# A change to a kernel

A Trainium2 kernel in raw Bass. Each change is traced through the code before it is run; then its result is given, and at the end why.

## The inputs

The reference program's inputs, by name, type and shape:

~~~text
x: float32 [4, 1024, 256]
ctx_1024: float32 [4, 77, 256]
L0_attn_Wq: float32 [256, 256]
L0_attn_Wk: float32 [256, 256]
L0_attn_Wv: float32 [256, 256]
L0_attn_Wb: float32 [256, 4]
L0_attn_conv_q_w: float32 [256, 4]
L0_attn_conv_k_w: float32 [256, 4]
L0_attn_conv_v_w: float32 [256, 4]
L0_attn_local_w: float32 [256, 7]
L0_attn_mid_w: float32 [256, 25]
L0_attn_r_w1: float32 [312, 624]
L0_attn_r_b1: float32 [624]
L0_attn_r_w2: float32 [624, 16]
L0_attn_r_b2: float32 [16]
L0_attn_mix_w: float32 [4, 64]
L0_attn_onorm_w: float32 [64]
L0_attn_Wo: float32 [256, 256]
L0_xattn_wq: float32 [256, 256]
L0_xattn_wk: float32 [256, 256]
L0_xattn_wv: float32 [256, 256]
L0_xattn_wo: float32 [256, 256]
L0_xattn_rel_bias: float32 [32, 16]
L0_ffn_w1: float32 [1024, 256]
L0_ffn_b1: float32 [1024]
L0_ffn_w2: float32 [256, 1024]
L0_ffn_b2: float32 [256]
L1_attn_k: float32 [2048, 256]
L1_attn_v: float32 [2048, 256]
L1_xattn_g_norm: float32 [256]
L1_xattn_null_kv: float32 [2, 64]
L1_xattn_Wq: float32 [256, 1024]
L1_xattn_Wkv: float32 [256, 2048]
L1_xattn_q_scale: float32 [64]
L1_xattn_k_scale: float32 [64]
L1_xattn_Wout: float32 [1024, 256]
L1_xattn_g_out: float32 [256]
L1_ffn_signatures_raw: float32 [64, 256]
L1_ffn_knot_values: float32 [8]
L1_ffn_temperature: float32 [1]
L1_ffn_compress_w1: float32 [256, 64]
L1_ffn_compress_b1: float32 [64]
L1_ffn_compress_w2: float32 [64, 2]
L1_ffn_compress_b2: float32 [2]
L1_ffn_spline_w1: float32 [64, 2, 16]
L1_ffn_spline_b1: float32 [64, 16]
L1_ffn_spline_w2: float32 [64, 16, 1]
L1_ffn_spline_b2: float32 [64, 1]
L1_ffn_directions: float32 [64, 256]
L1_ffn_norm_gamma: float32 [256]
L1_ffn_norm_beta: float32 [256]
L1_ffn_output_scale: float32 [1]
~~~

## The kernel

This version passes the check below. Parts that the changes do not touch are left out, as marked.

~~~python
from contextlib import ExitStack
import numpy as np
import concourse.bass as bass
from concourse import mybir
F32 = mybir.dt.float32
BF16 = mybir.dt.bfloat16
I32 = mybir.dt.int32
ALU = mybir.AluOpType
ACT = mybir.ActivationFunctionType
X = mybir.AxisListType.X
P = 128
NB = 4
D = 256
ND = D // P
L = 1024
NT = L // P
G = NB * P
H = 4
DH = D // H
NOUT = 4
KQ = 4
KL = 7
KM = 25
HV = KM - 1
PT = 12
NF = 2 * NOUT + 6
RH = 2 * (D + NF * H)
RM = 125
RC = -(-RH // RM)
MEM = 77
XH = 16
XD = D // XH
YD = 64
YI = XH * YD
YC = YI // P
MN = MEM + 1
HB = 4
NBK = 32
FF = 1024
FC = FF // P
BANK = 2048
BC = BANK // P
NTL = 64
NCL = 8
TPC = NTL // NCL
CH = 64
GR = 16
NK = 8
NS = NCL + NTL
TAB = 3 * GR + GR + 1 + D
EPS = 1e-5
ROUND = 1.5 * 2.0 ** 23
LEVELS = [2, 4, 8, 16, 32, 64]
BROW = MEM - 1 + L
class Steps:
    def __init__(self, eng, own, counts):
        self.eng, self.own, self.counts, self.past = eng, own, counts, []
    def __call__(self, ins, signal=None, lag=0):
        s = signal or self.own
        k = s.name
        self.counts[k] = self.counts.get(k, 0) + 1
        ins.then_inc(s, 1)
        self.past.append((s, self.counts[k]))
        if len(self.past) > lag:
            self.eng.wait_ge(*self.past[-1 - lag])
def bc(ap, n):
    return ap.unsqueeze(len(ap.shape)).broadcast_to(list(ap.shape) + [n])
def rows(ap, n):
    p, m = ap.shape
    return ap.unsqueeze(1).broadcast_to([p, n, m])
def rsqrt(eng, do, out, v, half, tmp):
    do(eng.tensor_scalar(half, v, -0.5, None, ALU.mult), lag=1)
    do(eng.tensor_scalar(out.bitcast(I32), v.bitcast(I32), -0.5, float(0x5F3759DF), ALU.mult, ALU.add))
    for _ in range(3):
        do(eng.tensor_tensor(tmp, out, out, ALU.mult))
        do(eng.tensor_tensor(tmp, tmp, half, ALU.mult))
        do(eng.scalar_tensor_tensor(out, tmp, 1.5, out, ALU.add, ALU.mult))
def decoder(nc, A, out, upto):
    ctx = ExitStack()
    with ctx:
        def sb(name, shape, dt=F32, c=ctx):
            return c.enter_context(nc.sbuf_tensor(name, shape, dt))
        def sem(name):
            return ctx.enter_context(nc.semaphore(name))
        PS = ctx.enter_context(nc.psum_tensor("PS", [P, 8, 512], F32))
        biasrow = nc.dram_tensor("biasrow", (XH, BROW), F32).ap()
        counts = {}
        ident = sb("ident", [P, P])
        identb = sb("identb", [P, P], BF16)
        maskU = sb("maskU", [P, P])
        maskI = sb("maskI", [P, P])
        mask1 = sb("mask1", [P, P])
        pairs = sb("pairs", [P, 6, P // 2], I32)
        twohead = sb("twohead", [P, 2])
        wqkv = sb("wqkv", [P, ND, 3 * D])
        wbeta = sb("wbeta", [P, ND, H])
        convw = sb("convw", [P, 3 * ND, KQ])
        localw = sb("localw", [P, ND, KL])
        midw = sb("midw", [P, ND, KM])
        rw1 = sb("rw1", [P, ND, RH])
        rw1f = sb("rw1f", [NF * H, RH])
        rb1 = sb("rb1", [RM, RC])
        rw2 = sb("rw2", [RM, RC, H * NOUT])
        rb2 = sb("rb2", [P, H * NOUT])
        mixw = sb("mixw", [P, D])
        onormw = sb("onormw", [P, D])
        wo0 = sb("wo0", [P, ND, D])
        xwq = sb("xwq", [P, ND, D])
        xwo = sb("xwo", [P, ND, D])
        xk = sb("xk", [P, ND, NB, 2, MEM])
        xv = sb("xv", [MEM, NB, D])
        f1 = sb("f1", [P, ND, FF], BF16)
        f2 = sb("f2", [P, FC, D], BF16)
        fb1 = sb("fb1", [P, FF])
        fb2 = sb("fb2", [P, D])
        finv = sb("finv", [P, 2])
        gram = sb("gram", [P, ND, D])
        ywq = sb("ywq", [P, ND, YI])
        yk = sb("yk", [P, YC, NB, MN])
        yv = sb("yv", [MN, NB, YI])
        ywo = sb("ywo", [P, YC, D])
        ygo = sb("ygo", [P, D])
        sigT = sb("sigT", [P, ND, NS])
        cw1 = sb("cw1", [P, ND, CH])
        cb1 = sb("cb1", [CH, 1])
        cw2 = sb("cw2", [CH, 2])
        cb2 = sb("cb2", [P, 2])
        knots = sb("knots", [P, NK])
        kdiff = sb("kdiff", [P, NK])
        table = sb("table", [NTL, TAB])
        firsts = sb("firsts", [P, NCL])
        ntemp = sb("ntemp", [P, 1])
        oscale = sb("oscale", [P, 1])
        gam = sb("gam", [P, D])
        bet = sb("bet", [P, D])
        hist = sb("hist", [P, 3 * ND, NB, KQ - 1])
        vh = sb("vh", [P, ND, NB, HV + P])
        S = sb("S", [P, NB, 2, P])
        xa = sb("xa", [P, NB, D])
        xb = sb("xb", [P, NB, D])
        xT = sb("xT", [P, ND, G])
        stat = sb("stat", [P, 3, 32])
        bst = sb("bst", [P, NB, 6])
        mv = sb("mv", [P, NB, 2])
        rstd = sb("rstd", [P, NB])
        pool_step, act_step, dve_step = sem("pool_step"), sem("act_step"), sem("dve_step")
        set_pool, set_act, set_dve = sem("set_pool"), sem("set_act"), sem("set_dve")
        loaded, init_done = sem("loaded"), sem("init_done")
        loop_sems = [pool_step, act_step, dve_step]
        def lsem(name):
            s = sem(name)
            loop_sems.append(s)
            return s
        def chunks(a):
            return a.rearrange("(c p) n -> p c n", p=P)
        def row(name, n, parts=P):
            return A[name].rearrange("(a n) -> a n", a=1).broadcast_to([parts, n])
        load_list = [
            (ident[:, :], A["c_ident"]), (maskU[:, :], A["c_maskU"]), (maskI[:, :], A["c_maskI"]),
            (mask1[:, :], A["c_mask1"]), (pairs[:, :, :], A["c_pairs"]), (twohead[:, :], A["c_twohead"]),
            (firsts[:, :], A["c_firsts"]),
            (wbeta[:, :, :], chunks(A["L0_attn_Wb"])),
            (convw[:, 0:2, :], chunks(A["L0_attn_conv_q_w"])), (convw[:, 2:4, :], chunks(A["L0_attn_conv_k_w"])),
            (convw[:, 4:6, :], chunks(A["L0_attn_conv_v_w"])),
            (localw[:, :, :], chunks(A["L0_attn_local_w"])), (midw[:, :, :], chunks(A["L0_attn_mid_w"])),
            (rw1[:, :, :], chunks(A["L0_attn_r_w1"][0:D, :])), (rw1f[:, :], A["L0_attn_r_w1"][D:, :]),
            (rw2[0:RM, 0:RC - 1, :], A["L0_attn_r_w2"][0:RM * (RC - 1), :].rearrange("(c p) n -> p c n", p=RM)),
            (rw2[0:RH - RM * (RC - 1), RC - 1, :], A["L0_attn_r_w2"][RM * (RC - 1):RH, :]),
            (rb1[0:RM, 0:RC - 1], A["L0_attn_r_b1"][0:RM * (RC - 1)].rearrange("(c p) -> p c", p=RM)),
            (rb1[0:RH - RM * (RC - 1), RC - 1:RC], A["L0_attn_r_b1"][RM * (RC - 1):RH].rearrange("(p a) -> p a", a=1)),
            (rb2[:, :], row("L0_attn_r_b2", H * NOUT)),
            (mixw[:, :], A["L0_attn_mix_w"].rearrange("(a h) d -> a (h d)", a=1).broadcast_to([P, D])),
            (wo0[:, :, :], chunks(A["L0_attn_Wo"])),
            (xwq[:, :, :], chunks(A["L0_xattn_wq"])), (xwo[:, :, :], chunks(A["L0_xattn_wo"])),
            (fb1[:, :], row("L0_ffn_b1", FF)), (fb2[:, :], row("L0_ffn_b2", D)),
            (ywq[:, :, :], chunks(A["L1_xattn_Wq"])), (ywo[:, :, :], chunks(A["L1_xattn_Wout"])),
            (ygo[:, :], row("L1_xattn_g_out", D)),
            (cw1[:, :, :], chunks(A["L1_ffn_compress_w1"])),
            (cb1[:, :], A["L1_ffn_compress_b1"].rearrange("(p a) -> p a", a=1)),
            (cw2[:, :], A["L1_ffn_compress_w2"]), (cb2[:, :], row("L1_ffn_compress_b2", 2)),
            (knots[:, :], row("L1_ffn_knot_values", NK)), (ntemp[:, :], row("L1_ffn_temperature", 1)),
            (oscale[:, :], row("L1_ffn_output_scale", 1)),
            (table[:, 0:2 * GR], A["L1_ffn_spline_w1"].rearrange("t i g -> t (i g)")),
            (table[:, 2 * GR:3 * GR], A["L1_ffn_spline_b1"]),
            (table[:, 3 * GR:4 * GR], A["L1_ffn_spline_w2"].rearrange("t g a -> t (g a)")),
            (table[:, 4 * GR:4 * GR + 1], A["L1_ffn_spline_b2"]),
            (table[:, 4 * GR + 1:4 * GR + 1 + D], A["L1_ffn_directions"]),
            (gam[:, :], row("L1_ffn_norm_gamma", D)), (bet[:, :], row("L1_ffn_norm_beta", D)),
        ]
        load_list += [(wqkv[:, :, i * D:(i + 1) * D], chunks(A[n])) for i, n in
                      enumerate(("L0_attn_Wq", "L0_attn_Wk", "L0_attn_Wv"))]
        load_list += [(onormw[:, h * DH:(h + 1) * DH], row("L0_attn_onorm_w", DH)) for h in range(H)]
        s1 = ExitStack()
        with s1:
            def tb(name, shape, dt=F32):
                return sb(name, shape, dt, s1)
            ctok = tb("ctok", [MEM, NB, D])
            cT = tb("cT", [P, ND, NB * MEM])
            xwkv = tb("xwkv", [P, ND, 2 * D])
            headmask = tb("headmask", [P, 2])
            ywkv = tb("ywkv", [P, ND, 2 * YI])
            ktok = tb("ktok", [MN, NB, YI])
            ksq = tb("ksq", [MN, YI])
            kss = tb("kss", [MN, 4, XH * NB])
            qks = tb("qks", [P, 2])
            gn = tb("gn", [P, ND])
            onehot = tb("onehot", [NBK, BROW])
            relb = tb("relb", [NBK, XH])
            browsb = tb("browsb", [XH, BROW])
            tmp_loads = [
                (ctok[:, :, :], A["ctx_rev"].rearrange("b m d -> m b d")),
                (xwkv[:, :, 0:D], chunks(A["L0_xattn_wk"])), (xwkv[:, :, D:2 * D], chunks(A["L0_xattn_wv"])),
                (headmask[:, :], A["c_headmask"]), (ywkv[:, :, :], chunks(A["L1_xattn_Wkv"])),
                (gn[:, :], A["L1_xattn_g_norm"].rearrange("(c p) -> p c", p=P)),
                (onehot[:, :], A["c_onehot"]), (relb[:, :], A["L0_xattn_rel_bias"]),
            ]
            tmp_loads += [(qks[k * YD:(k + 1) * YD, j:j + 1], A[n].rearrange("(p a) -> p a", a=1))
                          for k in range(2) for j, n in enumerate(("L1_xattn_q_scale", "L1_xattn_k_scale"))]
            tmp_loads += [(kv[MEM:MN, :, :].rearrange("p b (h d) -> p (b h) d", d=YD), rows(A["L1_xattn_null_kv"][j:j + 1, :], NB * XH))
                          for j, kv in enumerate((ktok, yv))]
# ... lines 221 to 227 left out
                def _(sp):
                    for n, (dst, src) in enumerate(all_loads):
                        if n % 2 == 0:
                            sp.dma_start(dst, src, allow_slow_non_contiguous=True).then_inc(loaded, 16)
                    sp.wait_ge(b_c, 3)
                    sp.dma_start(biasrow[:, :], browsb[:, :]).then_inc(b_out, 16)
                    sp.wait_ge(b_out, 16)
# ... lines 235 to 271 left out
                def _(act):
                    for n, (dst, src) in enumerate(all_loads):
                        if n % 2:
                            act.dma_start(dst, src, allow_slow_non_contiguous=True).then_inc(loaded, 16)
                    do = Steps(act, set_act, counts)
                    act.wait_ge(b_p, 1)
                    for n in range(3):
                        w = min(512, BROW - n * 512)
                        do(act.activation(browsb[:, n * 512:n * 512 + w], PS[0:XH, 4 + n, 0:w], ACT.Copy), b_c)
# ... lines 281 to 322 left out
            def tb(name, shape, dt=F32):
                return sb(name, shape, dt, s2)
# ... lines 325 to 341 left out
                def _(sp):
                    for dst, src in loads2:
                        sp.dma_start(dst, src).then_inc(loaded2, 16)
                @block.tensor
                def _(pe):
                    pe.wait_ge(loaded2, 16 * len(loads2))
                    for o in range(ND):
                        for n in range(BC):
                            m = pe.matmul(PS[:, o, 0:D], bkt[:, n, o * P:(o + 1) * P], bkt[:, n, :], start=n == 0, stop=n == BC - 1)
                    m.then_inc(gr_p, 1)
                    pe.wait_ge(ws_p, 1)
                    pe.matmul(PS[:, 2, 0:2], ones[:, :], wsum[:, :], start=True, stop=True).then_inc(ws_r, 1)
# ... lines 354 to 401 left out
            def __init__(self, name, src, dst, bank):
                self.src, self.dst, self.bank = src, dst, bank
                self.made, self.ready = lsem(name + "_turned"), lsem(name + "_T_ready")
# ... lines 405 to 409 left out
            def act(self, act, do):
                act.wait_ge(self.made, 1)
                do(act.activation(self.dst[:, 0, :], PS[:, self.bank, :], ACT.Copy), self.ready)
# ... lines 413 to 417 left out
        def load_x(sp, t):
            for b in range(NB):
                sp.dma_start(xa[:, b, :], A["x"][b, bass.ds(t * P, P), :]).then_inc(x_in, 16)
        def body(t):
            delta_attention(t)
            if upto >= 2:
                cross_attention0(t)
            if upto >= 3:
                ternary_ffn()
            if upto >= 4:
                bank_attention()
            if upto >= 5:
                cross_attention1()
            if upto >= 6:
                spline_ffn(t)
        def delta_attention(t):
            st = ExitStack()
            with st:
                def tb(name, shape, dt=F32):
                    return sb(name, shape, dt, st)
                qkT = tb("qkT", [P, 2 * ND, G])
                beta = tb("beta", [P, NB, H])
                nbeta = tb("nbeta", [P, NB, H])
                O4 = tb("O4", [P, NB, NOUT, D])
                sA = ExitStack()
                with sA:
                    acc = sb("acc", [P, 3 * ND, G], F32, sA)
                    raw = sb("raw", [P, 3 * ND, NB, KQ - 1 + P], F32, sA)
                    proj, copied, convd = lsem("proj"), lsem("proj_copied"), lsem("conv_done")
                    turn = Turn("x_group", xa, xT, 6)
                    with nc.Block() as block:
                        @block.tensor
                        def _(pe):
                            turn.pe(pe)
                            pe.wait_ge(turn.ready, 2)
                            for o in range(3 * ND):
                                for c in range(ND):
                                    m = pe.matmul(PS[:, o, :], wqkv[:, c, o * P:(o + 1) * P], xT[:, c, :], start=c == 0, stop=c == ND - 1)
                                m.then_inc(proj, 1)
                            for b in range(NB):
                                for c in range(ND):
                                    m = pe.matmul(PS[:, 6, b * H:(b + 1) * H], xT[:, c, b * P:(b + 1) * P], wbeta[:, c, :], start=c == 0, stop=c == ND - 1)
                            m.then_inc(proj, 1)
                        @block.scalar
                        def _(act):
                            do = Steps(act, act_step, counts)
                            turn.act(act, do)
                            def silu(o):
                                act.wait_ge(convd, o + 1)
                                src = acc[:, o, :]
                                if o < 2 * ND:
                                    do(act.activation(qkT[:, o, :], src, ACT.Silu))
                                else:
                                    do(act.activation(vh[:, o - 2 * ND, :, HV:HV + P], src.rearrange("p (b l) -> p b l", b=NB), ACT.Silu))
                            for o in range(3 * ND):
                                act.wait_ge(proj, o + 1)
                                do(act.activation(raw[:, o, :, KQ - 1:KQ - 1 + P], PS[:, o, :].rearrange("p (b l) -> p b l", b=NB), ACT.Copy), copied)
                                if o >= 2:
                                    silu(o - 2)
                            for o in range(3 * ND - 2, 3 * ND):
                                silu(o)
                            act.wait_ge(proj, 3 * ND + 1)
                            do(act.activation(beta[:, :, :].rearrange("p b h -> p (b h)"), PS[:, 6, 0:NB * H], ACT.Tanh, scale=0.5), copied)
                        @block.vector
                        def _(dve):
                            do = Steps(dve, dve_step, counts)
                            do(dve.tensor_copy(raw[:, :, :, 0:KQ - 1], hist[:, :, :, :]))
                            turn.dve(dve, do)
                            for o in range(3 * ND):
                                dve.wait_ge(copied, o + 1)
                                a = acc[:, o, :].rearrange("p (b l) -> p b l", b=NB)
                                do(dve.tensor_scalar(a, raw[:, o, :, 0:P], convw[:, o, 0:1], None, ALU.mult))
                                for k in range(1, KQ):
                                    do(dve.scalar_tensor_tensor(a, raw[:, o, :, k:k + P], convw[:, o, k:k + 1], a, ALU.mult, ALU.add),
                                       convd if k == KQ - 1 else None)
                                do(dve.tensor_copy(hist[:, o, :, :], raw[:, o, :, P:P + KQ - 1]))
                            dve.wait_ge(copied, 3 * ND + 1)
                            do(dve.tensor_scalar(beta[:, :, :], beta[:, :, :], 0.5, 0.5, ALU.mult, ALU.add))
                            do(dve.tensor_scalar(nbeta[:, :, :], beta[:, :, :], -1.0, None, ALU.mult))
                sQ = st.enter_context(ExitStack())
                kt = sb("kt", [P, NB, D], F32, sQ)
                kq = sb("kq", [P, NB, 2, 2 * P], F32, sQ)
                sB = ExitStack()
                with sB:
                    sq = sb("sq", [P, NB, 2 * D], F32, sB)
                    ss = sb("ss", [P, 4, NB * 2 * H], F32, sB)
                    tt, tcp, sqd, nrm, bk_p, bk_c = (lsem(n) for n in ("qkv_turned", "qkv_copied", "qk_squared", "qk_normed", "qk_back", "qk_back_copied"))
                    with nc.Block() as block:
                        @block.tensor
                        def _(pe):
                            for b in range(NB):
                                if b >= 2:
                                    pe.wait_ge(tcp, b - 1)
                                bn = 2 * (b % 2)
                                for o in range(2 * ND):
                                    pe.transpose(PS[:, bn, o * P:(o + 1) * P], qkT[:, o, b * P:(b + 1) * P], ident[:, :])
                                for o in range(ND):
                                    m = pe.transpose(PS[:, bn + 1, o * P:(o + 1) * P], vh[:, o, b, HV:HV + P], ident[:, :])
                                m.then_inc(tt, 1)
                            for b in range(NB):
                                pe.wait_ge(nrm, b + 1)
                                for pr in range(2):
                                    for w, src in enumerate((kt, xb)):
                                        m = pe.transpose(PS[:, 4 + b, (2 * pr + w) * P:(2 * pr + w + 1) * P], src[:, b, pr * P:(pr + 1) * P], ident[:, :])
                                m.then_inc(bk_p, 1)
                        @block.scalar
                        def _(act):
                            do = Steps(act, act_step, counts)
                            for b in range(NB):
                                act.wait_ge(tt, b + 1)
                                bn = 2 * (b % 2)
                                do(act.activation(sq[:, b, :], PS[:, bn, :], ACT.Square), sqd)
                                do(act.activation(xb[:, b, :], PS[:, bn, 0:D], ACT.Copy))
                                do(act.activation(kt[:, b, :], PS[:, bn, D:2 * D], ACT.Copy))
                                do(act.activation(O4[:, b, 3, :], PS[:, bn + 1, 0:D], ACT.Copy), tcp)
                            for b in range(NB):
                                act.wait_ge(bk_p, b + 1)
                                do(act.activation(kq[:, b, :, :].rearrange("p a n -> p (a n)"), PS[:, 4 + b, :], ACT.Copy))
                        @block.vector
                        def _(dve):
                            do = Steps(dve, dve_step, counts)
                            for b in range(NB):
                                dve.wait_ge(sqd, b + 1)
                                do(dve.tensor_reduce(ss[:, 0, b * 8:b * 8 + 8], sq[:, b, :].rearrange("p (h d) -> p h d", d=DH), X, ALU.add))
                            do(dve.tensor_scalar(ss[:, 0, :], ss[:, 0, :], 1e-12, None, ALU.add))
                            rsqrt(dve, do, ss[:, 1, :], ss[:, 0, :], ss[:, 2, :], ss[:, 3, :])
                            dve.wait_ge(tcp, NB)
                            for b in range(NB):
                                for w, m in enumerate((xb, kt)):
                                    v = m[:, b, :].rearrange("p (h d) -> p h d", d=DH)
                                    do(dve.tensor_tensor(v, v, bc(ss[:, 1, b * 8 + w * H:b * 8 + w * H + H], DH), ALU.mult), nrm if w else None)
                branch = sb("branch", [P, 2, ND, G], F32, sQ)
                U = sb("U", [P, NB, H, P], F32, sQ)
                KU = qkT[:, :, :].rearrange("p b (h n) -> p b h n", h=H)
                T = [O4[:, b, 0:2, :].rearrange("p w (h n) -> p (w h) n", n=P) for b in range(NB)]
                W = [O4[:, b, 2, :].rearrange("p (h n) -> p h n", h=H) for b in range(NB)]
                sC = ExitStack()
                with sC:
                    gp, m1, t0, up, uc, pp, pc, xp, xc = (lsem(n) for n in (
                        "kk_made", "pair_blocks", "T_start", "T_turned", "U_copied", "P_made", "P_copied", "X_made", "T_grown"))
                    jobs = [(w, c, k, kk, wt) for w, kk, k0, wt in ((0, KL, 0, localw), (1, KM, PT, midw)) for k in range(k0, kk) for c in range(ND)]
                    taps_p, prod_r = lsem("taps_added"), lsem("tap_products")
                    prod = sb("prod", [P, ND, G], F32, sC)
                    early = xb[:, :, :].rearrange("p (c k) d -> p c (k d)", c=ND)
                    def tap(eng, dst, c, k, kk, wt, first):
                        a = dst.rearrange("p (b l) -> p b l", b=NB)
                        v = vh[:, c, :, HV - (kk - 1) + k:HV - (kk - 1) + k + P]
                        if first:
                            return eng.tensor_scalar(a, v, wt[:, c, k:k + 1], None, ALU.mult)
                        return eng.scalar_tensor_tensor(a, v, wt[:, c, k:k + 1], a, ALU.mult, ALU.add)
                    slots = len(LEVELS) * NB * 2
                    def grown(m, s):
                        return m.rearrange("p h (n two s) -> p h n two s", two=2, s=s)[:, :, :, 0, :]
                    with nc.Block() as block:
                        @block.tensor
                        def _(pe):
                            for b in range(NB):
                                for h in range(H):
                                    r = slice((h % 2) * DH, (h % 2 + 1) * DH)
                                    m = pe.matmul(PS[:, 2 * b + h % 2, (h // 2) * P:(h // 2 + 1) * P], kq[r, b, h // 2, 0:P], kq[r, b, h // 2, 0:P], start=True, stop=True)
                                m.then_inc(gp, 1)
                            def turn_T(b, n):
                                pe.wait_ge(xc if n else t0, (n - 1) * NB + b + 1 if n else b + 1)
                                for h in range(H):
                                    m = pe.transpose(PS[:, 2 * b + 1, h * P:(h + 1) * P], T[b][:, h, :], ident[:, :])
                                m.then_inc(up, 1)
                            for b in range(NB):
                                turn_T(b, 0)
                            for n, s in enumerate(LEVELS):
                                for b in range(NB):
                                    for h in range(H):
                                        m = pe.matmul(PS[:, 2 * b, h * 64:(h + 1) * 64].rearrange("p (h n s) -> p h n s", h=1, s=s), KU[:, b, h, :],
                                                      grown(T[b][:, h:h + 1, :], s), start=True, stop=True)
                                    m.then_inc(pp, 1)
                                for b in range(NB):
                                    pe.wait_ge(pc, n * NB + b + 1)
                                    pe.wait_ge(uc, n * NB + b + 1)
                                    for h in range(H):
                                        m = pe.matmul(PS[:, 2 * b, 256 + h * 64:256 + (h + 1) * 64], U[:, b, h, :], W[b][:, h, :], start=True, stop=True)
                                    m.then_inc(xp, 1)
                                for b in range(NB):
                                    turn_T(b, n + 1)
                        @block.scalar
                        def _(act):
                            do = Steps(act, act_step, counts)
                            def product(k):
                                for c in range(ND):
                                    if k > 1:
                                        act.wait_ge(taps_p, ND * (k - 2) + c + 1)
                                    dst = (prod if k else early)[:, c, :].rearrange("p (b l) -> p b l", b=NB)
                                    do(act.activation(dst, vh[:, c, :, HV - (KM - 1) + k:HV - (KM - 1) + k + P], ACT.Copy, scale=midw[:, c, k:k + 1]), prod_r, lag=1)
                            for n in range(len(LEVELS) + 1):
                                for b in range(NB):
                                    act.wait_ge(up, n * NB + b + 1)
                                    do(act.activation(U[:, b, :, :].rearrange("p h n -> p (h n)"), PS[:, 2 * b + 1, :], ACT.Copy), uc)
                                    k = (n * NB + b) // 2
                                    if b % 2 and k < PT:
                                        product(k)
                        @block.gpsimd
                        def _(pool):
                            do = Steps(pool, pool_step, counts)
                            for b in range(NB):
                                pool.wait_ge(m1, b + 1)
                                do(pool.tensor_tensor(T[b], T[b], bc(nbeta[:, b, :], P), ALU.mult))
                                do(pool.tensor_tensor(T[b], T[b], rows(ident[:, :], H), ALU.add), t0)
                            for k in range(PT):
                                for c in range(ND):
                                    pool.wait_ge(prod_r, ND * k + c + 1)
                                    if k:
                                        do(pool.tensor_tensor(early[:, c, :], early[:, c, :], prod[:, c, :], ALU.add), taps_p, lag=1)
                        @block.vector
                        def _(dve):
                            do = Steps(dve, dve_step, counts)
                            done = [0, 0]
                            def conv():
                                done[0] += 1
                                while done[1] * slots < len(jobs) * done[0]:
                                    w, c, k, kk, wt = jobs[done[1]]
                                    do(tap(dve, branch[:, w, c, :], c, k, kk, wt, k == (PT if w else 0)), lag=1)
                                    done[1] += 1
                            for b in range(NB):
                                dve.wait_ge(gp, b + 1)
                                for dst, mask, sig in ((KU[:, b, :, :], maskU, None), (T[b], mask1, m1)):
                                    for k in range(2):
                                        kk = PS[:, 2 * b + k, 0:2 * P].rearrange("p (a n) -> p a n", a=2)
                                        do(dve.tensor_tensor(dst[:, k:H:2, :], kk, rows(mask[:, :], 2), ALU.mult), sig if k else None)
                            for n, s in enumerate(LEVELS):
                                for b in range(NB):
                                    dve.wait_ge(pp, n * NB + b + 1)
                                    do(dve.tensor_tensor(W[b], PS[:, 2 * b, 0:256].rearrange("p (h n) -> p h n", h=H), bc(nbeta[:, b, :], 64), ALU.mult), pc)
                                    conv()
                                for b in range(NB):
                                    dve.wait_ge(xp, n * NB + b + 1)
                                    e = grown(T[b], s)
                                    mask = rows(pairs[:, n, :], H).rearrange("p h (n s) -> p h n s", s=s)
                                    do(dve.copy_predicated(e, mask, PS[:, 2 * b, 256:512].rearrange("p (h n s) -> p h n s", h=H, s=s)), xc)
                                    conv()
                            dve.wait_ge(taps_p, ND * (PT - 1))
                            do(dve.tensor_tensor(branch[:, 1, :, :], branch[:, 1, :, :], early, ALU.add))
                            do(dve.tensor_copy(vh[:, :, :, 0:HV], vh[:, :, :, P:P + HV]))
                sD = ExitStack()
                with sD:
                    R = xb
                    u = O4[:, :, 2, :]
                    aT = KU
                    kqm, am = lsem("kq_made"), lsem("kq_masked")
                    ks, rd, um, ucp, om, ocp, sp_, bt = (lsem(n) for n in ("kS_made", "r_ready", "u_made", "u_copied", "o_made", "o_copied", "S_made", "branch_turned"))
                    with nc.Block() as block:
                        @block.tensor
                        def _(pe):
                            for b in range(NB):
                                for h in range(H):
                                    r = slice((h % 2) * DH, (h % 2 + 1) * DH)
                                    m = pe.matmul(PS[:, 2 * b + h % 2, (h // 2) * P:(h // 2 + 1) * P], kq[r, b, h // 2, 0:P], kq[r, b, h // 2, P:2 * P], start=True, stop=True)
                                m.then_inc(kqm, 1)
                            for b in range(NB):
                                pe.wait_ge(am, b + 1)
                                for pr in range(2):
                                    m = pe.matmul(PS[:, 2 * b, pr * P:(pr + 1) * P], kq[:, b, pr, 0:P], S[:, b, pr, :], start=True, stop=True)
                                m.then_inc(ks, 1)
                            for b in range(NB):
                                pe.wait_ge(rd, b + 1)
                                for h in range(H):
                                    m = pe.matmul(PS[:, 2 * b, 256 + h * DH:256 + (h + 1) * DH], U[:, b, h, :], R[:, b, h * DH:(h + 1) * DH], start=True, stop=True)
                                m.then_inc(um, 1)
                            for b in range(NB):
                                pe.wait_ge(ucp, b + 1)
                                for pr in range(2):
                                    pe.matmul(PS[:, 2 * b + 1, pr * P:(pr + 1) * P], kq[:, b, pr, P:2 * P], S[:, b, pr, :], start=True, stop=False, skip_group_check=True)
                                    for h in (2 * pr, 2 * pr + 1):
                                        m = pe.matmul(PS[:, 2 * b + 1, h * DH:(h + 1) * DH], aT[:, b, h, :], u[:, b, h * DH:(h + 1) * DH], start=False, stop=h % 2 == 1, skip_group_check=True)
                                m.then_inc(om, 1)
                                for pr in range(2):
                                    m = pe.matmul(PS[:, 2 * b + 1, 256 + pr * P:256 + (pr + 1) * P], kt[:, b, pr * P:(pr + 1) * P], u[:, b, pr * P:(pr + 1) * P], start=True, stop=True)
                                m.then_inc(sp_, 1)
                            for b in range(NB):
                                for w in range(2):
                                    for c in range(ND):
                                        m = pe.transpose(PS[:, 2 * b, (w * ND + c) * P:(w * ND + c + 1) * P], branch[:, w, c, b * P:(b + 1) * P], ident[:, :])
                                m.then_inc(bt, 1)
                        @block.scalar
                        def _(act):
                            do = Steps(act, act_step, counts)
                            for b in range(NB):
                                act.wait_ge(um, b + 1)
                                do(act.activation(u[:, b, :], PS[:, 2 * b, 256:512], ACT.Copy), ucp)
                            for b in range(NB):
                                act.wait_ge(sp_, b + 1)
                                do(act.activation(O4[:, b, 2, :], PS[:, 2 * b + 1, 0:256], ACT.Copy), ocp)
                            for b in range(NB):
                                act.wait_ge(bt, b + 1)
                                do(act.activation(O4[:, b, 0:2, :].rearrange("p w n -> p (w n)"), PS[:, 2 * b, :], ACT.Copy))
                        @block.vector
                        def _(dve):
                            do = Steps(dve, dve_step, counts)
                            for b in range(NB):
                                dve.wait_ge(kqm, b + 1)
                                for k in range(2):
                                    do(dve.tensor_tensor(aT[:, b, k:H:2, :], PS[:, 2 * b + k, 0:2 * P].rearrange("p (a n) -> p a n", a=2), rows(maskI[:, :], 2), ALU.mult),
                                       am if k else None)
                            for b in range(NB):
                                dve.wait_ge(ks, b + 1)
                                do(dve.tensor_tensor(R[:, b, :], O4[:, b, 3, :], PS[:, 2 * b, 0:D], ALU.subtract))
                                v = R[:, b, :].rearrange("p (h d) -> p h d", h=H)
                                do(dve.tensor_tensor(v, v, bc(beta[:, b, :], DH), ALU.mult), rd)
                            for b in range(NB):
                                dve.wait_ge(ocp, b + 1)
                                for k in range(2):
                                    r = slice(k * DH, (k + 1) * DH)
                                    dS = PS[r, 2 * b + 1, 256:512].rearrange("p (a n) -> p a n", a=2)[:, :, k * DH:(k + 1) * DH]
                                    do(dve.tensor_tensor(S[r, b, :, k * DH:(k + 1) * DH], S[r, b, :, k * DH:(k + 1) * DH], dS, ALU.add))
                sQ.close()
                fT = tb("fT", [NF * H, G])
                sE = ExitStack()
                with sE:
                    sqs = sb("sqs", [P, 2, NOUT * D], F32, sE)
                    crs = sb("crs", [P, 2, 6, D], F32, sE)
                    sm = sb("sm", [P, NB, NOUT * H], F32, sE)
                    s2_ = sb("s2_", [P, NB, NOUT * H], F32, sE)
                    F = sb("F", [P, NB, NF, H], F32, sE)
                    sd, cd, sr, fr, ft = (lsem(n) for n in ("squares", "crosses", "sums_taken", "features", "features_turned"))
                    with nc.Block() as block:
                        @block.scalar
                        def _(act):
                            do = Steps(act, act_step, counts)
                            for b in range(NB):
                                if b >= 2:
                                    act.wait_ge(sr, b - 1)
                                do(act.activation(sqs[:, b % 2, :], O4[:, b, :, :].rearrange("p i d -> p (i d)"), ACT.Square), sd)
                            act.wait_ge(ft, 1)
                            do(act.activation(fT[:, :], PS[0:NF * H, 0, :], ACT.Copy))
                        @block.gpsimd
                        def _(pool):
                            do = Steps(pool, pool_step, counts)
                            for b in range(NB):
                                if b >= 2:
                                    pool.wait_ge(sr, b - 1)
                                o = 0
                                for i in range(3):
                                    n = 3 - i
                                    do(pool.tensor_tensor(crs[:, b % 2, o:o + n, :], rows(O4[:, b, i, :], n), O4[:, b, i + 1:NOUT, :], ALU.mult),
                                       cd if i == 2 else None)
                                    o += n
                        @block.vector
                        def _(dve):
                            do = Steps(dve, dve_step, counts)
                            for b in range(NB):
                                do(dve.tensor_reduce(sm[:, b, :], O4[:, b, :, :].rearrange("p i (h d) -> p (i h) d", h=H), X, ALU.add))
                                dve.wait_ge(sd, b + 1)
                                do(dve.tensor_reduce(s2_[:, b, :], sqs[:, b % 2, :].rearrange("p (h d) -> p h d", d=DH), X, ALU.add))
                                dve.wait_ge(cd, b + 1)
                                do(dve.tensor_reduce(F[:, b, 2 * NOUT:NF, :].rearrange("p f h -> p (f h)"), crs[:, b % 2, :, :].rearrange("p f (h d) -> p (f h) d", h=H), X, ALU.add), sr)
                            mean = F[:, :, 0:2 * NOUT:2, :]
                            var = F[:, :, 1:2 * NOUT:2, :]
                            smv = sm[:, :, :].rearrange("p b (i h) -> p b i h", i=NOUT)
                            s2v = s2_[:, :, :].rearrange("p b (i h) -> p b i h", i=NOUT)
                            do(dve.tensor_scalar(mean, smv, 1.0 / DH, None, ALU.mult))
                            do(dve.tensor_tensor(sm[:, :, :], sm[:, :, :], sm[:, :, :], ALU.mult))
                            do(dve.tensor_scalar(sm[:, :, :], sm[:, :, :], 1.0 / DH, None, ALU.mult))
                            do(dve.tensor_tensor(s2_[:, :, :], s2_[:, :, :], sm[:, :, :], ALU.subtract))
                            do(dve.tensor_scalar(var, s2v, 1.0 / (DH - 1), None, ALU.mult))
                            do(dve.tensor_scalar(F[:, :, 2 * NOUT:NF, :], F[:, :, 2 * NOUT:NF, :], 1.0 / DH, None, ALU.mult), fr)
                        @block.tensor
                        def _(pe):
                            pe.wait_ge(fr, 1)
                            for b in range(NB):
                                m = pe.transpose(PS[0:NF * H, 0, b * P:(b + 1) * P], F[:, b, :, :].rearrange("p f h -> p (f h)"), ident[:, :])
                            m.then_inc(ft, 1)
                mix = tb("mix", [P, NB, D])
                sF = ExitStack()
                with sF:
                    h1 = sb("h1", [RM, RC, G], F32, sF)
                    lg = sb("lg", [P, NB * H, NOUT], F32, sF)
                    lm = sb("lm", [P, NB * H], F32, sF)
                    wO = sb("wO", [P, NOUT, D], F32, sF)
                    msq = sb("msq", [P, 2, NB, D], F32, sF)
                    mw = sb("mw", [P, NB, D], F32, sF)
                    ms = sb("ms", [P, 5, NB * H], F32, sF)
                    mw_r, mww_r, mn = lsem("mix_times_w1"), lsem("mix_times_w1w2"), lsem("mix_normed")
                    r1, r1c, r2, lr, ex, mx, m2, mt, mtc, wop = (lsem(n) for n in (
                        "router_h", "router_h_silu", "logits", "logits_less_max", "logits_exp", "mixed", "mix_squared", "mix_turned", "mix_turned_copied", "attn_out"))
                    with nc.Block() as block:
                        @block.tensor
                        def _(pe):
                            for m_ in range(RC):
                                w = min(RM, RH - m_ * RM)
                                cols = slice(m_ * RM, m_ * RM + w)
                                for c in range(ND):
                                    pe.matmul(PS[0:w, m_, :], rw1[:, c, cols], xT[:, c, :], start=c == 0, stop=False)
                                pe.matmul(PS[0:w, m_, :], rw1f[:, cols], fT[:, :], start=False, stop=True).then_inc(r1, 1)
                            for b in range(NB):
                                for m_ in range(RC):
                                    w = min(RM, RH - m_ * RM)
                                    if not b:
                                        pe.wait_ge(r1c, m_ + 1)
                                    m = pe.matmul(PS[:, 5, b * 16:(b + 1) * 16], h1[0:w, m_, b * P:(b + 1) * P], rw2[0:w, m_, :], start=m_ == 0, stop=m_ == RC - 1)
                            m.then_inc(r2, 1)
                            for b in range(NB):
                                pe.wait_ge(mn, b + 1)
                                for c in range(ND):
                                    m = pe.transpose(PS[:, b, c * P:(c + 1) * P], mix[:, b, c * P:(c + 1) * P], ident[:, :])
                                m.then_inc(mt, 1)
                            for b in range(NB):
                                pe.wait_ge(mtc, b + 1)
                                for c in range(ND):
                                    m = pe.matmul(PS[:, 4 + b, 0:D], qkT[:, c, b * P:(b + 1) * P], wo0[:, c, :], start=c == 0, stop=c == ND - 1)
                                m.then_inc(wop, 1)
                        @block.scalar
                        def _(act):
                            do = Steps(act, act_step, counts)
                            for m_ in range(RC):
                                w = min(RM, RH - m_ * RM)
                                act.wait_ge(r1, m_ + 1)
                                do(act.activation(h1[0:w, m_, :], PS[0:w, m_, :], ACT.Silu, bias=rb1[0:w, m_:m_ + 1]), r1c)
                            act.wait_ge(lr, 1)
                            do(act.activation(lg[:, :, :], lg[:, :, :], ACT.Exp), ex)
                            for b in range(NB):
                                act.wait_ge(mx, b + 1)
                                do(act.activation(msq[:, 0, b, :], mix[:, b, :], ACT.Square), m2)
                                act.wait_ge(mw_r, b + 1)
                                do(act.activation(msq[:, 1, b, :], mw[:, b, :], ACT.Square), m2)
                            for b in range(NB):
                                act.wait_ge(mt, b + 1)
                                do(act.activation(qkT[:, 0:ND, b * P:(b + 1) * P], PS[:, b, 0:D].rearrange("p (c i) -> p c i", c=ND), ACT.Copy), mtc)
                        @block.gpsimd
                        def _(pool):
                            do = Steps(pool, pool_step, counts)
                            for b in range(NB):
                                pool.wait_ge(mx, b + 1)
                                do(pool.tensor_tensor(mw[:, b, :], mix[:, b, :], mixw[:, :], ALU.mult), mw_r)
                            for b in range(NB):
                                pool.wait_ge(m2, 2 * b + 2)
                                do(pool.tensor_tensor(mix[:, b, :], mw[:, b, :], onormw[:, :], ALU.mult), mww_r)
                        @block.vector
                        def _(dve):
# ... lines 853 to 867 left out
                            for b in range(NB):
                                for k in range(2):
                                    dve.wait_ge(m2, 2 * b + k + 1)
                                    do(dve.tensor_reduce(ms[:, k, b * H:(b + 1) * H], msq[:, k, b, :].rearrange("p (h d) -> p h d", h=H), X, ALU.add),
                                       lag=0 if k and b == NB - 1 else 1)
                            do(dve.tensor_scalar(ms[:, 0, :], ms[:, 0, :], 1.0 / DH, EPS, ALU.mult, ALU.add))
                            rsqrt(dve, do, ms[:, 2, :], ms[:, 0, :], ms[:, 3, :], ms[:, 4, :])
# ... lines 875 to 913 left out
                def queries_dve(dve, do):
                    turn.dve(dve, do)
                    dve.wait_ge(b_in, 16 * XH)
# ... lines 917 to 937 left out
                    def _(sp):
                        before[0](sp)
# ... lines 940 to 985 left out
                    def _(act):
                        do = Steps(act, act_step, counts)
                        before[2](act, do)
                        def exp(b, half):
                            act.wait_ge(sl, 2 * b + half + 1)
                            v = sc[:, b % 2, 2 * half:2 * half + 2, :]
                            do(act.activation(v, v, ACT.Exp), sx)
                        exp(0, 0)
                        exp(0, 1)
                        for b in range(NB):
                            for half in range(2):
                                act.wait_ge(tp, 2 * b + half + 1)
                                do(act.activation(pT[:, 8 * half:8 * half + 8, :].rearrange("p (n h) i -> p n (h i)", n=2), PS[0:keys, 4 + 2 * half:6 + 2 * half, :], ACT.Copy), tcp)
                            if b + 1 < NB:
                                exp(b + 1, 0)
                            act.wait_ge(ot, b + 1)
                            if oc <= 4:
                                do(act.activation(oT[:, :, :].rearrange("p c i -> p (c i)"), PS[:, 6, 0:oc * P], ACT.Copy), otc)
                            else:
                                do(act.activation(oT[:, :, :].rearrange("p (n c) i -> p n (c i)", c=4), PS[:, 6:8, :], ACT.Copy), otc)
                            if b + 1 < NB:
                                exp(b + 1, 1)
# ... lines 1008 to 1060 left out
        def ternary_ffn():
            st = ExitStack()
            with st:
                PB = PS[:, :, :].bitcast(BF16)
# ... lines 1065 to 1097 left out
                    def _(pool):
                        do = Steps(pool, pool_step, counts)
                        do(pool.tensor_tensor(xaf[:, :, :], xa[:, :, :], rows(fb2[:, :], NB), ALU.add), xaf_r)
# ... lines 1101 to 1127 left out
                    def _(act):
                        do = Steps(act, act_step, counts)
                        act.wait_ge(q_t, 1)
                        do(act.activation(q1T[:, :, :], PB[:, 0:ND, 0:G], ACT.Copy), q_tc)
                        for b in range(NB):
                            act.wait_ge(h_r, 2 * b + 2)
                            do(act.activation(hb[:, b, :], hb[:, b, :], ACT.Gelu), g_r)
                            do(act.activation(hs[:, 1, :], hb[:, b, :], ACT.Square, accum_out=ss[:, b:b + 1]))
                        do(act.activation(t2, ss, ACT.Copy), s_r)
                        for b in range(NB):
                            act.wait_ge(q2t, b + 1)
                            do(act.activation(q2T[:, b % 2, :, :].rearrange("p c i -> p (c i)"), PB[:, b % 2, :], ACT.Copy), q2c)
# ... lines 1140 to 1209 left out
                    def _(act):
                        do = Steps(act, act_step, counts)
                        turn_x.act(act, do)
                        turn_xs.act(act, do)
                        for n in range(BC):
                            act.wait_ge(s_p, n + 1)
                            if n >= 3:
                                act.wait_ge(o_p, n - 2)
                            do(act.activation(gl[:, n % 3, :], PS[:, n % 3, :], ACT.Gelu), s_g)
                    @block.vector
                    def _(dve):
                        do = Steps(dve, dve_step, counts)
                        turn_x.dve(dve, do)
                        for b in range(NB):
                            dve.wait_ge(y_p, b + 1)
                            do(dve.tensor_tensor(xs[:, b, :], xa[:, b, :], PS[:, 2 + b, 0:D], ALU.mult), lag=0 if b == NB - 1 else 3)
                        do(dve.tensor_reduce(n2[:, 0, :], xs[:, :, :], X, ALU.add))
                        rsqrt(dve, do, n2[:, 1, :], n2[:, 0, :], n2[:, 2, :], n2[:, 3, :])
                        for b in range(NB):
                            do(dve.tensor_scalar(xs[:, b, :], xa[:, b, :], n2[:, 1, b:b + 1], float(np.sqrt(np.float32(BANK))), ALU.mult, ALU.mult), x_r,
                               lag=0 if b == NB - 1 else 3)
                        turn_xs.dve(dve, do)
                        dve.wait_ge(o_p, BC)
                        for b in range(NB):
                            do(dve.tensor_tensor(xb[:, b, :], xa[:, b, :], PS[:, 3 + b, 0:D], ALU.add), lag=0 if b == NB - 1 else 3)
                        layer_norm(dve, do, xa, xb)
# ... lines 1236 to 1315 left out
                    def _(sp):
                        sp.wait_ge(xab_r, 1)
                        sp.wait_ge(x_used, 1)
                        load_x(sp, t + 1)
                        for b in range(NB):
                            sp.wait_ge(x_done, b + 1)
                            sp.dma_start(out[b, bass.ds(t * P, P), :], xb[:, b, :]).then_inc(x_out, 16)
                    @block.gpsimd
                    def _(pool):
                        do = Steps(pool, pool_step, counts)
                        do(pool.tensor_tensor(xab[:, :, :], xa[:, :, :], rows(bet[:, :], NB), ALU.add), xab_r)
                    @block.tensor
                    def _(pe):
                        turn.pe(pe)
                        pe.wait_ge(turn.ready, 2)
                        for b in range(NB):
                            for c in range(ND):
                                m = pe.matmul(PS[:, 2, b * NS:(b + 1) * NS], xT[:, c, b * P:(b + 1) * P], sigT[:, c, :], start=c == 0, stop=c == ND - 1)
                        m.then_inc(s_p, 1)
                        for c in range(ND):
                            m = pe.matmul(PS[0:CH, 3, :], cw1[:, c, :], xT[:, c, :], start=c == 0, stop=c == ND - 1)
                        m.then_inc(h_p, 1)
                        pe.wait_ge(h_c, 1)
                        for b in range(NB):
                            m = pe.matmul(PS[:, 0, b * 2:(b + 1) * 2], hT[:, b * P:(b + 1) * P], cw2[:, :], start=True, stop=True)
                        m.then_inc(c_p, 1)
                        pe.wait_ge(o_r, 1)
                        for b in range(NB):
                            m = pe.transpose(PS[0:NTL, 1, b * P:(b + 1) * P], oh[:, b, NCL:NS], ident[:, :])
                        m.then_inc(o_t, 1)
                        pe.wait_ge(o_c, 1)
                        for b in range(NB):
                            m = pe.matmul(PS[:, 4 + b, 0:TAB], ohT[:, b * P:(b + 1) * P], table[:, :], start=True, stop=True)
                            m.then_inc(t_p, 1)
                    @block.scalar
                    def _(act):
                        do = Steps(act, act_step, counts)
                        turn.act(act, do)
                        act.wait_ge(h_p, 1)
                        do(act.activation(hT[:, :], PS[0:CH, 3, :], ACT.Gelu, bias=cb1[:, :]), h_c)
                        act.wait_ge(c_r, 1)
                        do(act.activation(cp[:, :, :], cp[:, :, :], ACT.Tanh), c_t)
                        act.wait_ge(s_p, 1)
                        do(act.activation(e[:, :, :].rearrange("p b n -> p (b n)"), PS[:, 2, 0:NB * NS], ACT.Exp, scale=ntemp[:, 0:1]), s_e)
                        act.wait_ge(o_t, 1)
                        do(act.activation(ohT[:, :], PS[0:NTL, 1, :], ACT.Copy), o_c)
# ... lines 1362 to 1425 left out
            def _(sp):
                load_x(sp, 0)
                sp.wait_ge(x_in, 16 * NB)
                sp.sem_clear(x_in)
# ... lines 1430 to 1433 left out
                def _(sp):
                    for s in (x_in, x_out):
                        sp.wait_ge(s, 16 * NB)
                        sp.sem_clear(s)
                @block.gpsimd
                def _(pool):
                    for s in loop_sems[0::4]:
                        pool.sem_clear(s)
                @block.scalar
                def _(act):
                    for s in loop_sems[1::4]:
                        act.sem_clear(s)
                @block.vector
                def _(dve):
                    for s in loop_sems[2::4]:
                        dve.sem_clear(s)
                @block.tensor
                def _(pe):
                    for s in loop_sems[3::4]:
                        pe.sem_clear(s)
# ... lines 1454 to 1473 left out
_INS = ['x', 'L0_attn_Wq', 'L0_attn_Wk', 'L0_attn_Wv', 'L0_attn_Wb', 'L0_attn_conv_q_w', 'L0_attn_conv_k_w',
# ... lines 1475 to 1492 left out
def program(nc, arrays, upto=6):
    A = {n: nc.dram_tensor("in_" + n, a.shape, mybir.dt.from_np(a.dtype), kind="ExternalInput").ap() for n, a in arrays.items()}
    out = nc.dram_tensor("out_x", (NB, L, D), F32, kind="ExternalOutput").ap()
    decoder(nc, A, out, upto)
    return nc
# ... lines 1498 to 1506 left out
~~~

## The check

Each version is built for the chip and then run in the instruction-level simulator with its race detector on. The run must end, and the outputs must be finite and agree with the reference within bounds. A version can fail by a data race, a semaphore race, a deadlock, NaN or inf, wrong values, a read of memory that it has not written, or a refusal by the build. The simulator fills memory that was never written with NaN and refuses most reads of bytes that still belong to an earlier tile. The race detector takes semaphore waits and drains, with what follows from them, as order. Queue order serves between TensorE's matmuls and transposes, except in the row-tile case below; on another engine it does not order a compute instruction's write after an earlier compute instruction's read, whatever the distance. It also counts as data races, when nothing orders them, two engines on one PSUM bank and 32-partition quadrant, reads included; two matmuls from different row tiles of one tiling mode into one bank and quadrant; and two Pool instructions in which different Q7 cores both read or both write the same 16 partitions, the cores being counted from each operand's start partition. A wait on an engine's compute instruction covers its earlier compute instructions. Most reads of SBUF or PSUM bytes last written under another tensor's name are refused, padding included.

## Change 1, to the kernel above

~~~diff
--- before.py
+++ after.py
@@ -22,7 +22,7 @@
 KL = 7
 KM = 25
 HV = KM - 1
-PT = 12
+PT = 16
 NF = 2 * NOUT + 6
 RH = 2 * (D + NF * H)
 RM = 125
@@ -610,9 +610,8 @@
                                 for b in range(NB):
                                     act.wait_ge(up, n * NB + b + 1)
                                     do(act.activation(U[:, b, :, :].rearrange("p h n -> p (h n)"), PS[:, 2 * b + 1, :], ACT.Copy), uc)
-                                    k = (n * NB + b) // 2
-                                    if b % 2 and k < PT:
-                                        product(k)
+                                    if n * NB + b < PT:
+                                        product(n * NB + b)
                         @block.gpsimd
                         def _(pool):
                             do = Steps(pool, pool_step, counts)
~~~

### Trace

1. The diff, in order.
 - Hunk 1: `PT` goes from 12 to 16. It sets where `jobs` starts for w=1, the `first` test in `conv`, the Pool loop length, the ACT guard, and DVE's wait `ND * (PT - 1)`. Buffers: `branch[:, 1]`, `early` (the bytes of `xb`), `prod`, `vh`, `midw`. Semaphores: `prod_r`, `taps_p`.
 - Hunk 2: ACT calls `product(n * NB + b)` after each U copy while the index is below 16, instead of after odd b with the index halved. No shape or PSUM bank changes.

2. Is each mid tap counted once? ACT makes k=0..15. The index runs 0,1,2,3 at n=0, 4..7 at n=1, and 12..15 at n=3. The loop has `len(LEVELS) + 1` = 7 trips of n, so all 16 occur and the guard is false from n=4. DVE takes k from `range(k0, kk)` = 16..24. That is 16+9=25=KM. DVE's first mid job has k=16, and `k == (PT if w else 0)` makes it the plain multiply, so `branch[:, 1]` is written before it is accumulated.

3. Does `conv` still issue every job? The jobs are 7·2 + 9·2 = 32, against 40 before; `slots` = 6·4·2 = 48. Call 1: 0<32, job 0. Call 2: 48<64, job 1. Call 3: 96<96 is false, none. Call 4: 96<128, job 2. Call 47: 31·48=1488<1504, job 31. Call 48: 1536<1536 is false. All 32 are issued, never two in one call.

4. Are the accumulating jobs ordered with lag=1? Between two conv calls stands a W multiply or a `copy_predicated` with lag 0, which waits for its own increment; a wait on an engine's compute instruction covers its earlier compute instructions. Job j is thus finished before job j+1. The Trainium skill, on the Vector engine's DRAIN, warns that the pipeline flush does not make a same-engine read-after-write safe; here semaphore waits do it. After job 31, call 48's `copy_predicated` waits before the branch add. A call with no job removes no needed wait.

5. ACT against Pool over `prod`. product(0) writes `early` c=0,1: prod_r 1,2. product(1) writes `prod`: prod_r 3,4, with no wait needed as no reader in this block precedes it. product(2) c=0 waits `taps_p` >= 1, which is Pool's k=1, c=0 add; c=1 waits 2. Middle trip k=8: waits 13 and 14, the adds of k=7. Last, k=15: waits 27 and 28, the adds of k=14. Each overwrite follows its reader, and the earlier ACT write of that slice follows transitively.

6. Pool's side. Add (k,c) waits `prod_r` >= 2k+c+1: for k=1 these are 3 and 4, after `early` is whole; for k=15 they are 31 and 32. Lag=1: after (k,1) is issued, Pool waits for (k,0), then issues (k+1,0). After (k+1,0) it waits for (k,1), then issues (k+1,1). Each read-modify-write of an `early` slice follows the previous one.

7. Can the earlier products deadlock? product(2) now comes before U copies 3 and 4. It needs Pool to be past its T loop, which needs `m1` up to 4. DVE gives those in its first loop, waiting only on `gp`; PE issues all four `gp` groups before any `turn_T`. Pool waits on neither `uc` nor `pp`. Thus PE stalling on `uc` cannot hold Pool, and ACT proceeds. At k=15 Pool's last need is prod_r 32, which ACT gives without a further level. No cycle.

8. Does product(0), now after U copy b=0 instead of b=1, overwrite a live `xb`? Its last readers are the transposes in block sB, whose results ACT copies to `kq` in that block, and that block precedes this one. Within sC only `early` uses `xb`; `R = xb` is written in the later block. The bytes are ACT-written under the name `xb` before Pool reads them.

9. The end. DVE waits `ND * (PT - 1)` = 30; Pool gives 15·2 = 30. The 30th add followed prod_r 32, so every ACT read of `vh` has ended before `vh[:, :, :, 0:HV]` is overwritten. DVE's own reads ended by step 4. Source 128..151 and destination 0..23 do not overlap.

10. Bounds and operands: k=15 reads `vh` columns 15..142 of 152, and `midw` column 15 of 25. The instruction forms are unchanged. U copies still sit behind `up`; after a U copy, PE rewrites bank 2b+1 only after its `uc` wait, so PSUM order holds.

11. Values: the 25 products are the same, only the grouping of the fp32 sum shifts. Later quantization and first-max choices could amplify rounding; those parts are partly left out, a small residual risk.

12. No fault found. The riskiest new access is ACT's faster rewriting of `prod`, closed by `act.wait_ge(taps_p, ND * (k - 2) + c + 1)`; the tail is closed by the wait for 30. The forecast is a pass.

Verdict before the run: it passes the check (chance of passing: 95 in 100).

### Result

The version passed the check.

## Why change 1 passed

A near version deadlocked:

~~~text
DeadlockException: Deadlock detected!
simulate(): machine quiescent with 8 timeline(s) still parked — deadlock:
  Core 0: PL waits for ACT, ACT waits for PL.
  The program has branches, so an instruction said to be still to come may never run.
  Core 0: PL is stuck at I-1535 (TensorTensor, kernel.py:627): tap_products (Sem147) is 28 and must be >= 29. ACT I-1274 (Activation, kernel.py:608) adds 1 on each pass of its loop, and ACT is stuck in that loop at I-1802; 27 more instructions would add to it.
[cut]
~~~

From that version to this one:

~~~diff
--- before.py
+++ after.py
@@ -611,7 +611,6 @@
                                     act.wait_ge(up, n * NB + b + 1)
                                     do(act.activation(U[:, b, :, :].rearrange("p h n -> p (h n)"), PS[:, 2 * b + 1, :], ACT.Copy), uc)
-                                    k = (n * NB + b) // 2
-                                    if b % 2 and k < PT:
-                                        product(k)
+                                    if n * NB + b < PT:
+                                        product(n * NB + b)
                         @block.gpsimd
                         def _(pool):
~~~

Raising `PT` to 16 makes Pool wait for `ND * PT` = 32 increments of `prod_r`, so ACT must make 16 products. Its calls sit in a loop with `len(LEVELS) + 1` = 7 trips of n and NB = 4 batches: 28 U copies. That supply is where the change could most easily have broken.

`if n * NB + b < PT: product(n * NB + b)` calls every index 0 to 15, all within n = 0..3, and gives exactly 32 increments.

The near version kept `k = (n * NB + b) // 2` with `if b % 2 and k < PT`. Only 14 of the 28 copies have odd b, and the last, n = 6 and b = 3, gives k = 27 // 2 = 13. ACT therefore raised `prod_r` to 28, while Pool's first wait for k = 14 asks for 29. The message says just that: `tap_products` is 28 and must be >= 29. With PT = 12 the halved index sufficed, since 12 is below 14.

The denser calls stay safe because `act.wait_ge(taps_p, ND * (k - 2) + c + 1)` holds each rewrite of `prod` until Pool has added the previous product. The deciding rule, that a wait needs enough increments, comes from the code's counts and is confirmed by the message.

On a chip. No chip run of this version is shown, and a pass in the simulator leaves that open.

The trace in hindsight. The forecast was right. Step 2 decided it: 7 trips of 4 copies hold all indices 0 to 15. Step 7 closed the wait cycle, with Pool's last need at 32. The counts come out again: 32 jobs over 48 slots, `taps_p` waits of 13 and 14 at k = 8 and 27 and 28 at k = 15, and a DVE wait of 30. The trace did not count the old guard's limit of 14 products, which is what made the second hunk necessary. Step 11 rested on left-out lines for any amplified rounding; the pass settles that doubt for the check's inputs, along with step 7's deadlock question.

To carry over. When a constant moves more work to a producer that is called from inside another loop, count how many calls that loop and its guard can make, and compare the total with the consumer's last wait.
